# A change to a kernel

A Trainium2 kernel in raw Bass. Each change is traced through the code before it is run; then its result is given, and at the end why.

## The inputs

From the reference program:

~~~python
kernel_name = 'mk_gps_d2_gnn_r16_1d46fa'
~~~

The reference program's inputs, by name, type and shape:

~~~text
x: float32 [3125, 256]
src: int32 [100000]
dst: int32 [100000]
L0_gnn_W_ae: float32 [256, 512]
L0_gnn_b_ae: float32 [512]
L0_gnn_W1: float32 [512, 512]
L0_gnn_b1: float32 [512]
L0_gnn_W2: float32 [512, 256]
L0_gnn_b2: float32 [256]
L0_mix_Wq: float32 [256, 256]
L0_mix_Wkv: float32 [512, 256]
L0_mix_Wproj: float32 [256, 256]
L0_mix_bproj: float32 [256]
L0_ffn_W_gat: float32 [256, 16]
L0_ffn_att_src: float32 [4, 4]
L0_ffn_att_dst: float32 [4, 4]
L0_ffn_b_gat: float32 [16]
L0_ffn_ln_gamma: float32 [16]
L0_ffn_ln_beta: float32 [16]
L0_ffn_W1: float32 [4, 256, 512]
L0_ffn_b1: float32 [4, 512]
L0_ffn_W2: float32 [4, 512, 256]
L0_ffn_b2: float32 [4, 256]
L0_ffn_edge_index: int32 [2, 65536]
L1_gnn_W1: float32 [256, 256]
L1_gnn_W2: float32 [256, 256]
L1_mix_Wqkv: float32 [768, 256]
L1_mix_bqkv: float32 [768]
L1_mix_Wproj: float32 [256, 256]
L1_mix_bproj: float32 [256]
L1_mix_temperature: float32 [1, 8, 1, 1]
L1_ffn_Wr: float32 [256, 8]
L1_ffn_br: float32 [8]
L1_ffn_W1: float32 [8, 256, 256]
L1_ffn_b1: float32 [8, 256]
L1_ffn_g1: float32 [8, 256]
L1_ffn_be1: float32 [8, 256]
L1_ffn_m1: float32 [8, 256]
L1_ffn_v1: float32 [8, 256]
L1_ffn_W2: float32 [8, 256, 256]
L1_ffn_b2: float32 [8, 256]
L1_ffn_g2: float32 [8, 256]
L1_ffn_be2: float32 [8, 256]
L1_ffn_m2: float32 [8, 256]
L1_ffn_v2: float32 [8, 256]
L1_ffn_Wo: float32 [8, 256, 256]
L1_ffn_bo: float32 [8, 256]
~~~

## The kernel

This version passes the check below. Parts that the changes do not touch are left out, as marked.

~~~python
from contextlib import ExitStack, contextmanager
import concourse.bass as bass
from concourse import mybir
ALU = mybir.AluOpType
ACT = mybir.ActivationFunctionType
F32 = mybir.dt.float32
F32R = mybir.dt.float32r
BF16 = mybir.dt.bfloat16
FP16 = mybir.dt.float16
I32 = mybir.dt.int32
I16 = mybir.dt.int16
AX = mybir.AxisListType
RMAX = bass.bass_isa.ReduceOp.max
ds = bass.ds
N = 3125
C = 256
T = 25
P = N // T
G = 5
TG = T // G
NG = TG * P
HALVES = ((0, 313), (313, 312))
HID = 512
# ... lines 24 to 29 left out
HEADS = 8
DH = C // HEADS
# ... lines 32 to 40 left out
LISTROWS = ELIST // SLOTS + 125 + 1
# ... lines 42 to 44 left out
PIECE = 16
# ... lines 46 to 57 left out
HROW = 16
# ... lines 59 to 70 left out
def graph_kernel(nc, a, out):
    with ExitStack() as top:
        part_sems = []
        def sem(name):
            part_sems.append(nc.alloc_semaphore(name=name))
            return part_sems[-1]
# ... lines 77 to 84 left out
        ps = top.enter_context(nc.psum_tensor("ps", [128, 8, 512], F32))
# ... lines 86 to 100 left out
        dinv = keep("dinv", [P, T])
# ... lines 102 to 111 left out
        class Steps:
            def __init__(self, eng, finished):
                self.eng, self.sem, self.base, self.n = eng, finished, 0, 0
            def __call__(self, ins, by_itself=False):
                self.n += 1
                ins.then_inc(self.sem, 1)
                if by_itself:
                    alone(self.eng, self.sem, self.base + self.n)
                else:
                    self.eng.wait_ge(self.sem, self.base + self.n)
            def late(self, ins, behind):
                self.n += 1
                ins.then_inc(self.sem, 1)
                alone(self.eng, self.sem, self.base + self.n - behind)
            def settle(self):
                self.eng.wait_ge(self.sem, self.base + self.n)
            @contextmanager
            def loop(self, count, each):
                base, n = self.base, self.n
                with self.eng.Fori(0, count) as i:
                    self.base, self.n = i * each + (base + n), 0
                    yield i
                    assert self.n == each, self.n
                if isinstance(count, int):
                    self.base, self.n = base, n + count * each
                else:
                    self.base, self.n = count * each + (base + n), 0
# ... lines 139 to 141 left out
        def load_all(eng, loads, landed):
            for dst, src in loads:
                eng.dma_start(dst, src).then_inc(landed, 16)
            eng.wait_ge(landed, 16 * len(loads))
        def row(name):
            return a[name].rearrange("(a n) -> a n", a=1)
        def rows(name, n):
            return a[name].partition_broadcast(n)
        def column_chunks(name):
            return a[name].rearrange("(c p) -> p c", p=128)
        def weight(ap):
            return ap.rearrange("(c p) n -> p c n", p=128)
# ... lines 154 to 171 left out
        with ExitStack() as phase:
            def s(name, shape, dt=F32):
                return phase.enter_context(nc.sbuf_tensor(name, shape, dt))
# ... lines 175 to 181 left out
            with ExitStack() as prep, nc.Block() as block:
# ... lines 183 to 218 left out
                dve_step = sem("prep_dve")
# ... lines 220 to 231 left out
                rows_out = sem("prep_rows_out")
# ... lines 233 to 540 left out
        class FoldedWeights:
# ... lines 542 to 552 left out
            def load(self, sp):
                with nc.allow_non_contiguous_dma(reason="biases as columns"):
                    for dst, src in ((self.w_ae, weight(a["L0_gnn_W_ae"])), (self.b_ae, column_chunks("L0_gnn_b_ae")),
                                     (self.w1, weight(a["L0_gnn_W1"]))):
                        sp.dma_start(dst[:], src).then_inc(self.landed, 16)
# ... lines 558 to 585 left out
        with sorting, nc.Block() as block:
# ... lines 587 to 658 left out
            dve_step = sem("places_dve")
# ... lines 660 to 794 left out
            def _(act):
                folded.evict(act)
                with act.Fori(0, PIECES // 2) as two:
                    for i in range(2):
                        piece = two * 2 + i
                        alone(act, counted, piece + 3)
                        nc.scalar.activation(chunk_counts[:, 0:OWN, ds(piece * PIECE, PIECE)],
                                             ps[:, 4 + i, 0:PIECE * OWN].rearrange("p (c d) -> p d c", d=OWN),
                                             ACT.Copy).then_inc(counts_out, 1)
                for f in range(OWN // FIVE):
                    act.wait_ge(scanned, f + 1)
                    nc.scalar.activation(upto_hi[:, f * FIVE:(f + 1) * FIVE, :].rearrange("p d c -> p (d c)"),
                                         upto[f % 2][:], ACT.Copy).then_inc(hi_out, 1)
# ... lines 808 to 811 left out
                def make_slots(piece, i, four):
                    act.wait_ge(act_slots, piece * (PIECE // 2) + (PIECE + four * 2))
                    for k in range(2):
                        c = four * 4 + 2 * k + 1
                        nc.scalar.activation(slot_sq[:, k, :], row_iota[:, 0:SLOTS], ACT.Square, bias=slot_of[i][:, c:c + 1],
                                             scale=-1.0).then_inc(slots_squared, 1)
                    for k in range(2):
# ... lines 819 to 821 left out
                        nc.scalar.activation(slot_hot[:, c % RING, :], slot_sq[:, k, :], ACT.Relu,
                                             bias=code[:, ds(piece * PIECE + c, 1)],
                                             scale=neg_code[:, ds(piece * PIECE + c, 1)]).then_inc(act_slots, 1)
# ... lines 825 to 848 left out
                nc.scalar.activation(list_codes, psflat[:, 6 * 512:6 * 512 + LISTROWS], ACT.Copy).then_inc(codes_out, 1)
                act.wait_ge(list_back, 1)
                whole = LISTROWS // 128
                nc.scalar.activation(list_turned[:, 0:whole, :].rearrange("p r s -> p (r s)"), psflat[:, 0:whole * 128],
                                     ACT.Copy).then_inc(list_back_out, 1)
                nc.scalar.activation(list_turned[0:LISTROWS % 128, whole, :], psflat[0:LISTROWS % 128, whole * 128:whole * 128 + 128],
                                     ACT.Copy).then_inc(list_back_out, 1)
            @block.vector
            def _(dve):
# ... lines 858 to 924 left out
                def pick(piece, i):
# ... lines 926 to 932 left out
                    step(nc.vector.tensor_tensor(pos[i][:], pos[i][:], ps[:, 4 + i, PIECE * OWNX:PIECE * (OWNX + 1)],
                                                 ALU.subtract))
                    dve.sem_inc(pos_made, 1)
                    step(nc.vector.tensor_scalar(row_of[i][:], pos[i][:], -(SLOTS - 1) / 2, 1.0 / SLOTS, ALU.add, ALU.mult))
                    step(nc.vector.tensor_scalar(row_of[i][:], row_of[i][:], ROUND, ROUND, ALU.add, ALU.subtract))
# ... lines 938 to 955 left out
                with step.loop(PIECES // 2 - 1, 14) as two:
# ... lines 957 to 966 left out
                step(nc.vector.tensor_scalar(most[:], most[:], ROUND, ROUND, ALU.add, ALU.subtract))
# ... lines 968 to 971 left out
                whole = LISTROWS // 128
                step(nc.vector.tensor_copy(list_rows[:, 0:whole, :], list_turned[:, 0:whole, :].bitcast(I16)))
                step(nc.vector.tensor_copy(list_rows[0:LISTROWS % 128, whole, :],
                                           list_turned[0:LISTROWS % 128, whole, :].bitcast(I16)))
                dve.sem_inc(list_ready, 1)
        class Parts:
            def __init__(self, tag, stack, width=C):
# ... lines 979 to 984 stand in the diff
                step(nc.vector.tensor_copy(third(0), whole))
                step(nc.vector.tensor_tensor(left, whole, third(0), ALU.subtract))
                step(nc.vector.tensor_copy(third(1), left))
                return nc.vector.tensor_tensor(third(2), left, third(1), ALU.subtract)
            def write(self, step, j, t, rows):
                whole = self.whole[:, ds(t, 1), 0:C].rearrange("p t c -> p (t c)")
                step(nc.vector.tensor_scalar(whole, rows, dinv[:, ds(t, 1)], None, ALU.mult))
                return self.split(step, whole, self.left[:, j, :],
                                  lambda i: self.thirds[:, ds(t, 1), i, 0:C].rearrange("p t c -> p (t c)"))
            def write_scales(self, step):
                step(nc.vector.tensor_copy(self.whole[:, :, C], dinv[:]))
                step(self.split(step, self.whole[:, :, C], self.left[:, 0, 0:T], lambda i: self.thirds[:, :, i, C]))
        def layer_norm(tag, xnT, parts=None, spill=False, pool_program=None, load=None):
            with ExitStack() as phase, nc.Block() as block:
                def s(name, shape, dt=F32):
                    return phase.enter_context(nc.sbuf_tensor(f"{tag}_{name}", shape, dt))
# ... lines 1001 to 1007 left out
                if parts:
                    parts.buffers(tag, phase)
                spilled = sem(f"{tag}_spilled")
                dve_step = sem(f"{tag}_dve")
# ... lines 1012 to 1016 left out
                first_out = sem(f"{tag}_first_third")
                whole_out = sem(f"{tag}_whole")
                left_out = sem(f"{tag}_left")
                second_out = sem(f"{tag}_second_third")
                third_out = sem(f"{tag}_last_third")
                def scaled(t):
                    return parts.whole[:, t, 0:C]
                def third(i, t):
                    return parts.thirds[:, t, i, 0:C]
                @block.vector
                def _(dve):
                    step = Steps(dve, dve_step)
                    step(nc.vector.tensor_tensor(neg_mean[:], stats[:, :, 1], stats[:, :, 4], ALU.add))
                    step(nc.vector.tensor_tensor(diff[:], stats[:, :, 1], stats[:, :, 4], ALU.subtract))
# ... lines 1031 to 1037 left out
                    if parts and parts.width > C:
                        parts.write_scales(step)
                    for t in range(T + 2 if parts else 0):
                        if t < T:
                            dve.wait_ge(transposed, t + 1)
                            if t >= TG:
                                dve.wait_ge(whole_out, t - TG + 1)
                            nc.vector.tensor_scalar(xs[:, t % TG, :], xres[:, t, :], neg_mean[:, t:t + 1],
                                                    rstd[:, t:t + 1], ALU.add, ALU.mult).then_inc(xs_ready, 1)
                        if 1 <= t <= T:
                            b = t - 1
                            dve.wait_ge(first_out, b + 1)
                            if b >= TG:
                                dve.wait_ge(third_out, b - TG + 1)
                            nc.vector.scalar_tensor_tensor(parts.left[:, b % TG, :], xs[:, b % TG, :], dinv[:, b:b + 1],
                                                           third(0, b), ALU.mult, ALU.subtract).then_inc(left_out, 1)
                        if t >= 2:
                            b = t - 2
                            dve.wait_ge(left_out, b + 1)
                            dve.wait_ge(second_out, b + 1)
                            nc.vector.tensor_tensor(third(2, b), parts.left[:, b % TG, :], third(1, b),
                                                    ALU.subtract).then_inc(third_out, 1)
# ... lines 1060 to 1080 left out
                def _(act):
# ... lines 1082 to 1084 left out
                    for t in range(T + 1 if parts else 0):
                        if t < T:
                            act.wait_ge(xs_ready, t + 1)
                            nc.scalar.activation(third(0, t), xs[:, t % TG, :], ACT.Copy,
                                                 scale=dinv[:, t:t + 1]).then_inc(first_out, 1)
                            nc.scalar.activation(scaled(t), xs[:, t % TG, :], ACT.Copy,
                                                 scale=dinv[:, t:t + 1]).then_inc(whole_out, 1)
                        if t >= 1:
                            b = t - 1
                            act.wait_ge(left_out, b + 1)
                            nc.scalar.activation(third(1, b), parts.left[:, b % TG, :],
                                                 ACT.Copy).then_inc(second_out, 1)
                            act.wait_ge(transposed, b + (TG + 1))
                            nc.scalar.activation(xnT[:, :, b * P:(b + 1) * P],
                                                 ps[:, b % TG, 0:2 * P].rearrange("p (c n) -> p c n", c=2),
                                                 ACT.Copy).then_inc(copied, 1)
                    if not parts:
                        with act.Fori(0, G) as g:
                            for j in range(TG):
                                t = g * TG + j
                                alone(act, transposed, t + (TG + 1))
                                nc.scalar.activation(xnT[:, :, ds(t * P, P)],
                                                     ps[:, j, 0:2 * P].rearrange("p (c n) -> p c n", c=2),
                                                     ACT.Copy).then_inc(copied, 1)
# ... lines 1109 to 1121 left out
        class TilesAhead:
# ... lines 1123 to 1125 left out
            def load(self, sp):
                for t, b in enumerate(self.near):
                    sp.dma_start(b[:, 0:N], adjacency[t, :, :]).then_inc(self.landed[t], 16)
        def aggregate_feed(tag, phase, parts, ahead, given=()):
# ... lines 1130 to 1180 left out
        def aggregate_and_transpose(tag, parts, aggT, sT, ahead):
            width = C + 1
            with ExitStack() as phase, nc.Block() as block:
# ... lines 1184 to 1210 left out
                def _(act):
                    act.sem_inc(taken, TG)
                    with act.Fori(0, G) as g:
                        for j in range(TG):
                            t = g * TG + j
                            alone(act, summed, t + (TG + 1))
                            nc.scalar.activation(rowsb[:, j, 0:width], ps[0:P, j, 0:width], ACT.Copy,
                                                 scale=dinv[:, ds(t, 1)]).then_inc(taken, 1)
# ... lines 1219 to 1231 left out
        def aggregate_parts_and_transpose(tag, parts, aggT, ahead):
            with ExitStack() as phase, nc.Block() as block:
                sync, begin, tensor, pad, summed, taken = aggregate_feed(tag, phase, parts, ahead)
# ... lines 1235 to 1257 left out
                def _(dve):
# ... lines 1259 to 1261 left out
                    with dve.Fori(0, G) as g:
                        for j in range(TG):
                            t = g * TG + j
                            dve.wait_ge(summed, t + (TG + 1))
                            nc.vector.tensor_scalar(rowsb[:, j, :], ps[0:P, j, 0:C], dinv[:, ds(t, 1)], None,
# ... lines 1267 to 1269 left out
                                                  ps[:, 5 + j % 3, 0:2 * P].rearrange("p (c n) -> p c n", c=2)
                                                  ).then_inc(copied, 1)
        with ExitStack() as layer:
            aggT = layer.enter_context(nc.sbuf_tensor("aggT0", [128, 2, N], F32))
            spare = layer.enter_context(nc.sbuf_tensor("spare0", [128, WIDE], F32))
            sT = spare[0:1, 0:N]
# ... lines 1276 to 1305 stand in the diff
                        pe.wait_ge(landed, 32)
                        with pe.Fori(0, G) as g:
                            piece = 0
                            for first, n in HALVES:
                                for m in range(4):
                                    pe.wait_ge(piece_out, g * 8 + (piece + 1))
                                    o = ps[:, piece % 2, 0:n]
                                    cols = slice(m * 128, (m + 1) * 128)
                                    for c in range(2):
                                        nc.tensor.matmul(o, folded.w[:, c, cols], aggT[:, c, ds(g * NG + first, n)],
                                                         start=(c == 0), stop=False)
# ... lines 1317 to 1324 stand in the diff
                                                            w2[:, c, :], start=(c == 0), stop=(c == 3))
                                last.then_inc(rows_done, 1)
                    @block.scalar
                    def _(act):
                        act.wait_ge(landed, 32)
                        act.sem_inc(piece_out, 2)
                        with act.Fori(0, G) as g:
                            piece = 0
                            for first, n in HALVES:
                                for m in range(4):
                                    act.wait_ge(piece_done, g * 8 + (piece + 1))
# ... lines 1336 to 1350 stand in the diff
                    b2 = phase.enter_context(nc.sbuf_tensor("gcn_b2", [P, C], F32))
                    pre = phase.enter_context(nc.sbuf_tensor("gcn_pre", [P, TG, C], F32))
                    sig = phase.enter_context(nc.sbuf_tensor("gcn_sig", [P, TG, C], F32))
                    b2_landed = sem("gcn_b2_landed")
                    xn_landed = sem("xn0_landed")
                    sig_ready = sem("gcn_sig_ready")
                    added = sem("gcn_added")
# ... lines 1358 to 1362 left out
                    def _(dve):
# ... lines 1364 to 1366 left out
                        with dve.Fori(0, G) as g:
                            for j in range(TG):
                                t = g * TG + j
                                dve.wait_ge(summed, t + (TG + 1))
                                nc.vector.scalar_tensor_tensor(pre[:, j, :], ps[0:P, j, 0:C], dinv[:, ds(t, 1)], b2[:],
# ... lines 1372 to 1376 left out
                    def _(act):
                        act.dma_start(b2[:], rows("L0_gnn_b2", P)).then_inc(b2_landed, 16)
# ... lines 1379 to 1387 left out
            with ExitStack() as mix:
# ... lines 1389 to 1391 left out
                with ExitStack() as phase, nc.Block() as block:
                    def s(name, shape, dt=F32):
                        return phase.enter_context(nc.sbuf_tensor(name, shape, dt))
# ... lines 1395 to 1462 left out
                    def _(act):
                        act.wait_ge(masked, 7)
                        for t in range(T):
                            j = t % TG
                            act.wait_ge(kv_done, t + 1)
                            nc.scalar.activation(kneg[:, j, :], ps[0:P, 2 + t % 4, 0:C], ACT.Relu,
                                                 scale=-1.0).then_inc(k_neg_out, 1)
                            nc.scalar.activation(vx[:, j, :, 0:128],
                                                 ps[0:P, 2 + t % 4, C:2 * C].rearrange("p (a n) -> p a n", a=2),
                                                 ACT.Copy).then_inc(kv_out, 1)
                            act.wait_ge(k_neg_out, t + 1)
                            nc.scalar.activation(kex[:, j, :], kneg[:, j, :], ACT.Exp, scale=-1.0).then_inc(kv_out, 1)
                            for piece in q_after[t]:
                                n = Q_PIECES[piece][1]
                                act.wait_ge(q_done, piece + 1)
                                nc.scalar.activation(neg[:, piece % 4, 0:n], ps[:, piece % 2, 0:n], ACT.Relu,
                                                     scale=-1.0).then_inc(q_neg_out, 1)
                                act.wait_ge(q_neg_out, piece + 1)
                                nc.scalar.activation(ex[:, piece % 4, 0:n], neg[:, piece % 4, 0:n], ACT.Exp,
                                                     scale=-1.0).then_inc(q_exp_out, 1)
# ... lines 1483 to 1500 left out
                with ExitStack() as phase, nc.Block() as block:
                    def s(name, shape, dt=F32):
                        return phase.enter_context(nc.sbuf_tensor(name, shape, dt))
# ... lines 1504 to 1509 left out
                    dve_step = sem("proj0_dve")
# ... lines 1511 to 1514 left out
                    rows_done = sem("proj0_rows")
                    biased = sem("proj0_biased")
                    rows_out = sem("proj0_rows_out")
# ... lines 1518 to 1528 left out
                    def _(pe):
                        for i in range(T + 4):
# ... lines 1531 to 1548 left out
                            if t >= 0:
# ... lines 1550 to 1552 left out
                                if t >= 4:
                                    pe.wait_ge(rows_out, t - 3)
# ... lines 1555 to 1557 left out
                                last.then_inc(rows_done, 1)
                    @block.scalar
                    def _(act):
                        for t in range(T):
                            act.wait_ge(turned, t + 1)
                            if t >= TG:
                                act.wait_ge(rows_done, t - TG + 1)
                            nc.scalar.activation(attT[:, t % TG, :, :].rearrange("p c n -> p (c n)"),
                                                 ps[:, 2 + t % 2, 0:2 * P], ACT.Copy).then_inc(attT_out, 1)
                    @block.vector
                    def _(dve):
                        step = Steps(dve, dve_step)
                        for i in range(T + 6):
# ... lines 1571 to 1583 left out
                            if 0 <= t < T:
                                dve.wait_ge(biased, t // TG + 1)
                                dve.wait_ge(rows_done, t + 1)
                                nc.vector.tensor_tensor(xres[:, t, :], ps[0:P, 4 + t % 4, 0:C], xres[:, t, :],
                                                        ALU.add).then_inc(rows_out, 1)
                            t = i - 6
                            if t >= 0:
                                dve.wait_ge(rows_out, t + 1)
# ... lines 1592 to 1595 left out
        with ExitStack() as layer:
            xnT = layer.enter_context(nc.sbuf_tensor("xnT1", [128, 2, N], F32))
            layer_norm("ln1", xnT)
            first_w1 = layer.enter_context(nc.sbuf_tensor("ew1_0", [128, 2, HID], F32))
            first_w2 = layer.enter_context(nc.sbuf_tensor("ew2_0", [128, 4, C], F32))
# ... lines 1601 to 1603 left out
            def load_expert(sp, e, w1, w2):
                sp.dma_start(w1[:], weight(a["L0_ffn_W1"][e, :, :])).then_inc(w_landed[e % 2], 16)
                sp.dma_start(w2[:], weight(a["L0_ffn_W2"][e, :, :])).then_inc(w_landed[e % 2], 16)
            table_thirds = layer.enter_context(nc.sbuf_tensor("table_thirds", [P, 3, TIERS, HROW, MIDS], BF16))
            with ExitStack() as phase, nc.Block() as block:
                def s(name, shape, dt=F32):
                    return phase.enter_context(nc.sbuf_tensor(name, shape, dt))
# ... lines 1611 to 1615 left out
                left = s("table_left", [P, T, HROW])
                landed = sem("gat_landed")
                piece_done = sem("gat_piece")
                piece_out = sem("gat_piece_out")
                turned = sem("gat_turned")
                turned_out = sem("gat_turned_out")
                dve_step = sem("gat_dve")
# ... lines 1623 to 1693 left out
            with ExitStack() as routed:
                sums_got = routed.enter_context(nc.sbuf_tensor("sums_got", [128, OWN, ACCS], F32))
                with ExitStack() as phase, nc.Block() as block:
                    def s(name, shape, dt=F32):
                        return phase.enter_context(nc.sbuf_tensor(name, shape, dt))
# ... lines 1699 to 1774 left out
                    rows_out = sem("exp0_rows_out")
# ... lines 1776 to 1804 left out
                    dve_step = sem("att_dve")
# ... lines 1806 to 2089 left out
                    w1 = [first_w1, s("ew1_1", [128, 2, HID])]
                    w2 = [first_w2, s("ew2_1", [128, 4, C])]
                    b1 = s("eb1", [128, EXPERTS0, 4])
# ... lines 2093 to 2098 left out
                    piece_out = sem("exp0_piece_out")
                    rows_done = sem("exp0_rows")
                    rows_stored = [sem(f"exp0_stored{j}") for j in range(TG)]
                    @block.sync
                    def _(sp):
                        def load(e):
                            load_expert(sp, e, w1[e % 2], w2[e % 2])
                        with nc.allow_non_contiguous_dma(reason="biases as columns"):
                            sp.dma_start(b2, a["L0_ffn_b2"].rearrange("e c -> (e c)").partition_broadcast(3)
                                         ).then_inc(b2_landed, 16)
                            sp.dma_start(b1[:], a["L0_ffn_b1"].rearrange("e (c p) -> p e c", p=128)).then_inc(b1_landed, 16)
# ... lines 2110 to 2161 left out
                    def _(pe):
                        def piece_of(e, i, g, piece):
                            first, n = HALVES[piece // 4]
                            m = piece % 4
                            pe.wait_ge(piece_out, (g + e * G) * 8 + (piece + 1))
# ... lines 2167 to 2170 left out
                        def row_of(e, i, g, j):
                            run = g + e * G
                            if j == 0:
                                pe.wait_ge(piece_out, run * 8 + 10)
# ... lines 2175 to 2181 left out
                            last.then_inc(rows_done, 1)
# ... lines 2183 to 2243 left out
                    def _(act):
# ... lines 2245 to 2248 left out
                        act.sem_inc(piece_out, 2)
                        act.sem_inc(rows_out, TG)
# ... lines 2251 to 2253 left out
                        def expert(e, start, stop, after_piece=None, after_row=None):
                            with act.Fori(start, stop) as g:
                                piece = 0
                                for first, n in HALVES:
                                    for m in range(4):
                                        alone(act, piece_done, g * 8 + (e * (8 * G) + piece + 1))
                                        nc.scalar.activation(hT[:, m, first:first + n], ps[:, piece % 2, 0:n], ACT.Gelu,
                                                             bias=b1[:, e:e + 1, m]).then_inc(piece_out, 1)
# ... lines 2262 to 2264 left out
                                for j in range(TG):
# ... lines 2266 to 2272 left out
                                    alone(act, rows_done, g * TG + (e * T + j + 1))
                                    nc.scalar.activation(y, ps[0:P, Y_BANK[j], 0:C], ACT.Copy).then_inc(rows_out, 1)
                        def keep_key(b):
                            alone(act, key_back, b + 2)
                            alone(act, key_stored, b * 16 + 16)
                            nc.scalar.activation(key_turned[:], ps[0:TURNED, 7, 0:128], ACT.Copy).then_inc(key_out, 1)
# ... lines 2279 to 2300 left out
                        def gate_steps(rows):
                            if rows == 0:
                                act.wait_ge(var_ready, 1)
                                nc.scalar.activation(gstd, gvar, ACT.Sqrt).then_inc(std_ready, 1)
                            if rows == 3:
                                act.wait_ge(marks_ready, 1)
                                nc.scalar.activation(odds, odds, ACT.Exp).then_inc(odds_ready, 1)
                        act.wait_ge(picks_over, 1)
                        expert(3, 0, 3)
                        expert(3, 3, 4, after_row=gate_steps)
                        expert(3, 4, G)
        end_part()
        with ExitStack() as layer:
            scaled = ExitStack()
# ... lines 2315 to 2323 stand in the diff
                with ExitStack() as phase, nc.Block() as block:
# ... lines 2325 to 2342 stand in the diff
                        pe.wait_ge(landed, 32)
                        with pe.Fori(0, G) as g:
                            piece = 0
                            for first, n in HALVES:
                                for m in range(2):
                                    pe.wait_ge(piece_out, g * 4 + (piece + 1))
                                    for c in range(2):
                                        last = nc.tensor.matmul(ps[:, piece % 2, 0:n], w1[:, c, m * 128:(m + 1) * 128],
                                                                aggT[:, c, ds(g * NG + first, n)],
# ... lines 2352 to 2359 stand in the diff
                                                            start=(c == 0), stop=(c == 1))
                                last.then_inc(rows_done, 1)
                    @block.scalar
                    def _(act):
                        act.sem_inc(piece_out, 2)
                        with act.Fori(0, G) as g:
                            piece = 0
                            for first, n in HALVES:
                                for m in range(2):
                                    act.wait_ge(piece_done, g * 4 + (piece + 1))
# ... lines 2370 to 2384 stand in the diff
                @block.tensor
                def _(pe):
                    tensor(pe, begin(pe))
                @block.vector
                def _(dve):
                    pad(dve)
                    dve.sem_inc(taken, TG)
                    with dve.Fori(0, G) as g:
                        for j in range(TG):
# ... lines 2394 to 2396 left out
                            nc.vector.scalar_tensor_tensor(x_t, ps[0:P, j, 0:C], dinv[:, ds(t, 1)], x_t,
                                                           ALU.mult, ALU.add).then_inc(taken, 1)
            scaled.close()
            u = layer.enter_context(nc.sbuf_tensor("u1", [P, T, C], F32))
            xnT = layer.enter_context(nc.sbuf_tensor("xnT2_again", [128, 2, N], F32))
            with ExitStack() as mix:
# ... lines 2403 to 2422 left out
                AHEAD_TILES = 5
                EARLY_TILES = 4
                SPLIT_TILES = 5
                thirds = m("q_thirds", [P, AHEAD_TILES, HEADS, 3, DH], BF16)
# ... lines 2427 to 2432 left out
                def split(step, t, signal, done):
                    at = t % AHEAD_TILES
                    q_t = u[:, t, 0:C].rearrange("p (h d) -> p h d", h=HEADS)
                    step(nc.gpsimd.tensor_copy(thirds[:, at, :, 0, :], q_t))
                    step(nc.gpsimd.tensor_tensor(less[:], q_t, thirds[:, at, :, 0, :], ALU.subtract))
                    step(nc.gpsimd.tensor_copy(thirds[:, at, :, 1, :], less[:]))
                    nc.gpsimd.tensor_tensor(half_rows[:, at, :, :], q_t[:, :, 0:HALF], q_t[:, :, HALF:DH],
                                            ALU.mult).then_inc(signal, 1)
                    nc.gpsimd.tensor_tensor(thirds[:, at, :, 2, :], less[:], thirds[:, at, :, 1, :],
                                            ALU.subtract).then_inc(signal, 1)
# ... lines 2443 to 2471 left out
                with ExitStack() as phase, nc.Block() as block:
                    def s(name, shape, dt=F32):
                        return phase.enter_context(nc.sbuf_tensor(name, shape, dt))
# ... lines 2475 to 2509 left out
                    dve_step = sem("mix1_dve")
# ... lines 2511 to 2585 left out
                    def _(pe):
# ... lines 2587 to 2607 left out
                        for t in range(T):
# ... lines 2609 to 2613 left out
                            parts = ((4 + t % 2 * 2, slice(0, 2 * C)), (5 + t % 2 * 2, slice(2 * C, 3 * C)))
# ... lines 2615 to 2648 left out
                    def _(act):
# ... lines 2650 to 2668 left out
                        for quad in range(2):
                            act.wait_ge(kv_turned, 1 + quad)
                            nc.scalar.activation(w_main[:, quad, 0, :], ps[:, 4 + quad, 0:128], ACT.Copy,
                                                 scale=factors[:, 0:1])
# ... lines 2673 to 2740 left out
                    def s(name, shape, dt=F32):
                        return phase.enter_context(nc.sbuf_tensor(name, shape, dt))
# ... lines 2743 to 2984 left out
                with ExitStack() as phase, nc.Block() as block:
                    def s(name, shape, dt=F32):
                        return phase.enter_context(nc.sbuf_tensor(name, shape, dt))
# ... lines 2988 to 2990 left out
                    rows_done = sem("proj1_rows")
                    biased = sem("proj1_biased")
                    rows_out = sem("proj1_rows_out")
# ... lines 2994 to 3025 left out
        with ExitStack() as layer:
            xnT = layer.enter_context(nc.sbuf_tensor("xnT3", [128, 2, N], F32))
            shares = layer.enter_context(nc.sbuf_tensor("shares", [P, T, EXPERTS1], F32))
            norm_scale = layer.enter_context(nc.sbuf_tensor("norm_scale", [128, 2, EXPERTS1, 2], F32))
# ... lines 3030 to 3049 left out
            with ExitStack() as phase, nc.Block() as block:
                def s(name, shape, dt=F32):
                    return phase.enter_context(nc.sbuf_tensor(name, shape, dt))
# ... lines 3053 to 3060 left out
                piece_out = sem("router_piece_out")
                turned = sem("router_turned")
                turned_out = sem("router_turned_out")
                dve_step = sem("router_dve")
# ... lines 3065 to 3131 left out
            with ExitStack() as phase, nc.Block() as block:
                def s(name, shape, dt=F32):
                    return phase.enter_context(nc.sbuf_tensor(name, shape, dt))
                w1, w2, wo = ([first, s(f"{n}_1", [128, 2, C])] for n, first in zip(("f1", "f2", "fo"), f_first))
# ... lines 3136 to 3141 left out
                piece_out = sem("exp1_piece_out")
                rows_done = sem("exp1_rows")
                rows_out = sem("exp1_rows_out")
                @block.sync
                def _(sp):
                    def load(i, e):
                        for buf, name in ((w1, "W1"), (w2, "W2"), (wo, "Wo")):
                            sp.dma_start(buf[i][:], a[f"L1_ffn_{name}"][e, :, :].rearrange("e (c p) n -> p (e c) n", p=128)
                                         ).then_inc(w_landed[i], 16)
# ... lines 3151 to 3257 left out
~~~

## The check

Each version is built for the chip and then run in the instruction-level simulator with its race detector on. The run must end, and the outputs must be finite and agree with the reference within bounds. A version can fail by a data race, a semaphore race, a deadlock, NaN or inf, wrong values, a read of memory that it has not written, or a refusal by the build. The simulator fills memory that was never written with NaN and refuses most reads of bytes that still belong to an earlier tile.

## Change 1, to the kernel above

~~~diff
--- before.py
+++ after.py
@@ -979,6 +979,8 @@
                 self.width = width
                 self.whole = stack.enter_context(nc.sbuf_tensor(f"{tag}_u", [P, T, width], F32))
                 self.thirds = stack.enter_context(nc.sbuf_tensor(f"{tag}_u_thirds", [P, T, 3, width], BF16))
+            def third(self, i, t):
+                return self.thirds[:, ds(t, 1), i, 0:C].rearrange("p t c -> p (t c)")
             def buffers(self, tag, stack):
                 self.left = stack.enter_context(nc.sbuf_tensor(f"{tag}_u_left", [P, TG, C], F32))
             def split(self, step, whole, left, third):
@@ -1276,30 +1278,37 @@
             with ExitStack() as conv:
                 near = [conv.enter_context(nc.sbuf_tensor(f"near0_{b}", [128, WIDE], F32)) for b in range(2)]
                 ahead_a, ahead_b = TilesAhead("agg0a", near), TilesAhead("agg0b", near)
+                b1 = conv.enter_context(nc.sbuf_tensor("gcn_b1", [128, 4], F32))
+                w2 = conv.enter_context(nc.sbuf_tensor("gcn_w2", [128, 4, C], F32))
+                landed = sem("mlp0_landed")
+                def load_ahead(sp):
+                    ahead_a.load(sp)
+                    with nc.allow_non_contiguous_dma(reason="biases as columns"):
+                        sp.dma_start(b1[:], column_chunks("L0_gnn_b1")).then_inc(landed, 16)
+                    sp.dma_start(w2[:], weight(a["L0_gnn_W2"])).then_inc(landed, 16)
                 with ExitStack() as first:
                     parts = Parts("agg0", first, C + 1)
                     with ExitStack() as norm:
                         layer_norm("ln0", norm.enter_context(nc.sbuf_tensor("xnT0", [128, 2, N], F32)), parts=parts,
-                                   spill=True, load=ahead_a.load)
+                                   spill=True, load=load_ahead)
                     aggregate_and_transpose("agg0a", parts, aggT, sT, ahead_a)
                 parts = Parts("gcn", conv)
                 with ExitStack() as phase, nc.Block() as block:
                     def s(name, shape, dt=F32):
                         return phase.enter_context(nc.sbuf_tensor(name, shape, dt))
                     parts.buffers("mlp0", phase)
-                    b1 = s("gcn_b1", [128, 4])
-                    w2 = s("gcn_w2", [128, 4, C])
                     h1T = s("h1T", [128, 4, NG])
-                    landed = sem("mlp0_landed")
                     piece_done = sem("mlp0_piece")
                     piece_out = sem("mlp0_piece_out")
                     rows_done = sem("mlp0_rows")
                     rows_out = sem("mlp0_rows_out")
-                    dve_step = sem("mlp0_dve")
+                    whole_out = sem("mlp0_whole")
+                    first_out = sem("mlp0_first_third")
+                    left_out = sem("mlp0_left")
+                    second_out = sem("mlp0_second_third")
+                    third_out = sem("mlp0_last_third")
                     @block.sync
                     def _(sp):
-                        with nc.allow_non_contiguous_dma(reason="biases as columns"):
-                            load_all(sp, ((b1[:], column_chunks("L0_gnn_b1")), (w2[:], weight(a["L0_gnn_W2"]))), landed)
                         ahead_b.load(sp)
                     @block.tensor
                     def _(pe):
@@ -1317,8 +1326,8 @@
                                     nc.tensor.matmul(o, folded.b[0:1, cols], sT[0:1, ds(g * NG + first, n)],
                                                      start=False, stop=True).then_inc(piece_done, 1)
                                     piece += 1
-                            pe.wait_ge(piece_out, g * 8 + 10)
                             for j in range(TG):
+                                pe.wait_ge(piece_out, g * 8 + (6 if (j + 1) * P <= HALVES[0][1] else 10))
                                 pe.wait_ge(rows_out, g * TG + (j + 1))
                                 for c in range(4):
                                     last = nc.tensor.matmul(ps[0:P, 2 + j, 0:C], h1T[:, c, j * P:(j + 1) * P],
@@ -1336,15 +1345,39 @@
                                     nc.scalar.activation(h1T[:, m, first:first + n], ps[:, piece % 2, 0:n], ACT.Sigmoid,
                                                          bias=b1[:, m:m + 1]).then_inc(piece_out, 1)
                                     piece += 1
+                            for j in range(TG + 1):
+                                t = g * TG + j
+                                if j < TG:
+                                    act.wait_ge(rows_done, t + 1)
+                                    nc.scalar.activation(parts.third(0, t), ps[0:P, 2 + j, 0:C], ACT.Copy,
+                                                         scale=dinv[:, ds(t, 1)]).then_inc(first_out, 1)
+                                if j > 0:
+                                    act.wait_ge(left_out, t)
+                                    nc.scalar.activation(parts.third(1, t - 1), parts.left[:, j - 1, :],
+                                                         ACT.Copy).then_inc(second_out, 1)
                     @block.vector
                     def _(dve):
                         dve.sem_inc(rows_out, TG)
-                        step = Steps(dve, dve_step)
-                        with step.loop(G, 4 * TG) as g:
-                            for j in range(TG):
+                        with dve.Fori(0, G) as g:
+                            for j in range(TG + 1):
                                 t = g * TG + j
-                                dve.wait_ge(rows_done, t + 1)
-                                parts.write(step, j, t, ps[0:P, 2 + j, 0:C]).then_inc(rows_out, 1)
+                                if j < TG:
+                                    dve.wait_ge(rows_done, t + 1)
+                                    nc.vector.tensor_scalar(parts.whole[:, ds(t, 1), 0:C].rearrange("p t c -> p (t c)"),
+                                                            ps[0:P, 2 + j, 0:C], dinv[:, ds(t, 1)], None,
+                                                            ALU.mult).then_inc(whole_out, 1)
+                                    dve.wait_ge(whole_out, t + 1)
+                                    dve.wait_ge(first_out, t + 1)
+                                    nc.vector.tensor_tensor(parts.left[:, j, :],
+                                                            parts.whole[:, ds(t, 1), 0:C].rearrange("p t c -> p (t c)"),
+                                                            parts.third(0, t), ALU.subtract).then_inc(left_out, 1)
+                                    dve.sem_inc(rows_out, 1)
+                                if j > 0:
+                                    dve.wait_ge(left_out, t)
+                                    dve.wait_ge(second_out, t)
+                                    nc.vector.tensor_tensor(parts.third(2, t - 1), parts.left[:, j - 1, :],
+                                                            parts.third(1, t - 1), ALU.subtract).then_inc(third_out, 1)
+                        dve.wait_ge(third_out, T)
                 xnT = aggT
                 with ExitStack() as phase, nc.Block() as block:
                     sync, begin, tensor, pad, summed, taken = aggregate_feed("agg0b", phase, parts, ahead_b, [spare])
@@ -2315,9 +2348,16 @@
             near = [scaled.enter_context(nc.sbuf_tensor(f"near1_{b}", [128, WIDE], F32)) for b in range(2)]
             ahead_a, ahead_b = TilesAhead("agg1a", near), TilesAhead("agg1b", near)
             parts = Parts("gnn1", scaled)
+            w1 = scaled.enter_context(nc.sbuf_tensor("gnn1_w1", [128, 2, C], F32))
+            w2 = scaled.enter_context(nc.sbuf_tensor("gnn1_w2", [128, 2, C], F32))
+            landed = sem("mlp1_landed")
+            def load_ahead(sp):
+                ahead_a.load(sp)
+                sp.dma_start(w1[:], weight(a["L1_gnn_W1"])).then_inc(landed, 16)
+                sp.dma_start(w2[:], weight(a["L1_gnn_W2"])).then_inc(landed, 16)
             with ExitStack() as norm:
                 layer_norm("ln2", norm.enter_context(nc.sbuf_tensor("xnT2", [128, 2, N], F32)), parts=parts, spill=True,
-                           load=ahead_a.load)
+                           load=load_ahead)
             with ExitStack() as conv:
                 aggT = conv.enter_context(nc.sbuf_tensor("aggT1", [128, 2, N], F32))
                 aggregate_parts_and_transpose("agg1a", parts, aggT, ahead_a)
@@ -2325,18 +2365,18 @@
                     def s(name, shape, dt=F32):
                         return phase.enter_context(nc.sbuf_tensor(name, shape, dt))
                     parts.buffers("mlp1", phase)
-                    w1 = s("gnn1_w1", [128, 2, C])
-                    w2 = s("gnn1_w2", [128, 2, C])
                     hT = s("gnn1_hT", [128, 2, NG])
-                    landed = sem("mlp1_landed")
-                    dve_step = sem("mlp1_dve")
+                    whole_out = sem("mlp1_whole")
+                    first_out = sem("mlp1_first_third")
+                    left_out = sem("mlp1_left")
+                    second_out = sem("mlp1_second_third")
+                    third_out = sem("mlp1_last_third")
                     piece_done = sem("mlp1_piece")
                     piece_out = sem("mlp1_piece_out")
                     rows_done = sem("mlp1_rows")
                     rows_out = sem("mlp1_rows_out")
                     @block.sync
                     def _(sp):
-                        load_all(sp, ((w1[:], weight(a["L1_gnn_W1"])), (w2[:], weight(a["L1_gnn_W2"]))), landed)
                         ahead_b.load(sp)
                     @block.tensor
                     def _(pe):
@@ -2352,8 +2392,8 @@
                                                                 start=(c == 0), stop=(c == 1))
                                     last.then_inc(piece_done, 1)
                                     piece += 1
-                            pe.wait_ge(piece_out, g * 4 + 6)
                             for j in range(TG):
+                                pe.wait_ge(piece_out, g * 4 + (4 if (j + 1) * P <= HALVES[0][1] else 6))
                                 pe.wait_ge(rows_out, g * TG + (j + 1))
                                 for c in range(2):
                                     last = nc.tensor.matmul(ps[0:P, 2 + j, 0:C], hT[:, c, j * P:(j + 1) * P], w2[:, c, :],
@@ -2370,15 +2410,39 @@
                                     nc.scalar.activation(hT[:, m, first:first + n], ps[:, piece % 2, 0:n],
                                                          ACT.Relu).then_inc(piece_out, 1)
                                     piece += 1
+                            for j in range(TG + 1):
+                                t = g * TG + j
+                                if j < TG:
+                                    act.wait_ge(rows_done, t + 1)
+                                    nc.scalar.activation(parts.third(0, t), ps[0:P, 2 + j, 0:C], ACT.Copy,
+                                                         scale=dinv[:, ds(t, 1)]).then_inc(first_out, 1)
+                                if j > 0:
+                                    act.wait_ge(left_out, t)
+                                    nc.scalar.activation(parts.third(1, t - 1), parts.left[:, j - 1, :],
+                                                         ACT.Copy).then_inc(second_out, 1)
                     @block.vector
                     def _(dve):
                         dve.sem_inc(rows_out, TG)
-                        step = Steps(dve, dve_step)
-                        with step.loop(G, 4 * TG) as g:
-                            for j in range(TG):
+                        with dve.Fori(0, G) as g:
+                            for j in range(TG + 1):
                                 t = g * TG + j
-                                dve.wait_ge(rows_done, t + 1)
-                                parts.write(step, j, t, ps[0:P, 2 + j, 0:C]).then_inc(rows_out, 1)
+                                if j < TG:
+                                    dve.wait_ge(rows_done, t + 1)
+                                    nc.vector.tensor_scalar(parts.whole[:, ds(t, 1), 0:C].rearrange("p t c -> p (t c)"),
+                                                            ps[0:P, 2 + j, 0:C], dinv[:, ds(t, 1)], None,
+                                                            ALU.mult).then_inc(whole_out, 1)
+                                    dve.wait_ge(whole_out, t + 1)
+                                    dve.wait_ge(first_out, t + 1)
+                                    nc.vector.tensor_tensor(parts.left[:, j, :],
+                                                            parts.whole[:, ds(t, 1), 0:C].rearrange("p t c -> p (t c)"),
+                                                            parts.third(0, t), ALU.subtract).then_inc(left_out, 1)
+                                    dve.sem_inc(rows_out, 1)
+                                if j > 0:
+                                    dve.wait_ge(left_out, t)
+                                    dve.wait_ge(second_out, t)
+                                    nc.vector.tensor_tensor(parts.third(2, t - 1), parts.left[:, j - 1, :],
+                                                            parts.third(1, t - 1), ALU.subtract).then_inc(third_out, 1)
+                        dve.wait_ge(third_out, T)
             with ExitStack() as phase, nc.Block() as block:
                 sync, begin, tensor, pad, summed, taken = aggregate_feed("agg1b", phase, parts, ahead_b)
                 block.sync(sync)
~~~

### Trace

1. The diff, hunk by hunk.
 - Parts: new method `third(i, t)`, a view of `thirds`.
 - Layer 0 setup: `b1` (16 bytes), `w2` (4096 bytes) and `landed` move from the mlp0 phase to `conv`. `load_ahead` issues them after `ahead_a.load` inside ln0.
 - mlp0 semaphores: `dve_step` goes; whole, first, left, second and third semaphores arrive. `load_all` leaves SP.
 - mlp0 PE: the single wait `g * 8 + 10` becomes a wait per row, 6 or 10.
 - mlp0 ACT: a row loop reads banks 2 to 6 and writes third 0, then third 1 from `left`.
 - mlp0 DVE: writes `whole`, `left` and third 2.
 - Layer 1: the same edits for mlp1, with `w1` and `w2` (2048 bytes each) and row waits of 4 or 6.

2. Does `third` name the right bytes? It returns `thirds[:, ds(t, 1), i, 0:C]` flattened, which is what `write` passes to `split`. Both MLP parts ("gcn", "gnn1") have width 256. The last `t - 1` is 4*5+5-1 = 24, and `third(1, t - 1)` is reached only for j > 0, so the lowest index is 0. Bounds hold.

3. Are the weights landed before use? mlp0 has two increments of 16 on `landed`. PE has `pe.wait_ge(landed, 32)` and ACT has `act.wait_ge(landed, 32)` before its first bias read. Only the full total meets 32, so the shared semaphore is safe. In mlp1 PE waits for 32 and the Relu takes no bias. The removed SP wait protected nothing on SP: `ahead_b.load` fills `near`, whose agg-a readers belong to an earlier block. `load_ahead` is handed to `layer_norm` before `w1`, `w2` or `landed` is bound again, so its closure sees the right tensors. The line of `layer_norm` that calls `load` is left out; its argument takes `sp` in both versions.

4. Space. Layer 0 holds 4112 more bytes during ln0, agg0a and agg0b; layer 1 holds 4096 more during its phases. The adjacency ring, `WIDE` and the kept tensors are left out, so the total cannot be formed. The move adds nothing to the MLP phases themselves. A residual risk remains.

5. Do the earlier row waits cover `h1T`? (j+1)*125 is 125, 250, 375, 500, 625, so j = 0 and 1 use the short wait. `piece_out` starts at 2, and the first four activations write m = 0..3 of columns 0:313, giving g*8+6. Rows 0 and 1 read columns 0:250. Row 2 reads 250:375 and waits for g*8+10, all eight. In mlp1 two activations per half give 4, and four give 6. While row 0 runs, ACT may write columns 313:625, which are disjoint. The next group's writes to `h1T` wait for `piece_done`, raised by matmuls behind the row matmuls; the Trainium skill's TensorE page says that matmuls complete in program order. Closed.

6. DVE and ACT, g = 0, j = 0: `rows_done` = 1. DVE writes `whole[0]` and waits `whole_out` 1. ACT writes third(0,0), `first_out` 1. DVE subtracts into `left[0]`, `left_out` 1. At j = 1, ACT waits `rows_done` 2, makes third(0,1), waits `left_out` 1 and makes third(1,0). DVE makes left(1), then waits `left_out` 1 and `second_out` 1 and writes third(2,0). At j = 5, t = 5, both finish row 4 with value 5. Group 2 runs t from 10 to 15 in the same way. In the last group t ends at 25, and all counts end at 25, matching `dve.wait_ge(third_out, T)`.

7. Can these waits form a cycle? ACT trip j needs left(t-1), which needs first(t-1). DVE's wait for second(t-1) comes after its own left(t), and ACT makes second(t-1) after first(t) without needing left(t). PE may run ahead into pieces 0 and 1 of g+1, then waits for `piece_out`; it has already issued all five rows of g, so ACT's row loop can finish first. Row (g, j) needs `rows_out` g*5+j+1, given by group g-1, which ACT finishes before the pieces of g. No cycle.

8. When may PE rewrite bank 2+j? `dve.sem_inc(rows_out, 1)` is a sequencer increment and says nothing of unfinished instructions by itself. Before it DVE waits `whole_out` t+1 (its own PSUM read is over) and `first_out` t+1 (ACT's read is over). The subtraction still in flight reads SBUF only. PE at g = 1, j = 0 waits for 6 = 5 initial + 1, so both readers of bank 2 are done. Each semaphore has one incrementing engine, so no wait can be met by another engine's increment.

9. Is `left[:, j]` free at t+5? ACT's read is closed by `second_out`. DVE's own read for third(2, t) is followed by a later `whole` instruction and a wait on its increment before the rewrite. For t = 4, that read is in trip 5, and group 1 begins with `whole[5]` and `wait_ge(whole_out, 6)`. VectorE is strict FIFO by the Trainium skill's TensorE page, and the later increment comes from an engine instruction behind the read. The old path ordered this through `rows_out` and PE; the new one does so through `whole_out`. `layer_norm` waits on `third_out` explicitly here. A detector that refused to infer completion of the earlier instruction would object, but the FIFO path carries the order.

10. Bank sharing: after `rows_done` t+1, ACT's `activation(parts.third(0, t), ps[0:P, 2 + j, 0:C]` and DVE's `tensor_scalar(... ps[0:P, 2 + j, 0:C]` may read the same bank together. The Trainium skill's PSUM page says that ScalarE and VectorE reads of one bank and quadrant at once raise a collision on silicon. That is a real hardware hazard. In the simulator, both are reads of unchanged bytes and values cannot differ; whether its detector counts a read against a read is not shown by the printed lines. This stays the main doubt.

11. Legality and values: ACT reads fp32 PSUM and writes bf16 SBUF with a `[P,1]` scale; DVE's second operation has two SBUF inputs starting at partition 0. Third 0 is the rounded product, and `left` subtracts exactly what was stored, so the three parts still sum to `whole`, even if ACT and DVE differ slightly in the product. `third_out` is waited on before the block ends; the last ACT write is covered by `second_out` 25.

12. Weighing: counts, buffer reuse and weight loads all close. The riskiest new access is the paired read of bank 2+j. Against PE it is closed by `dve.wait_ge(first_out, t + 1)` before `dve.sem_inc(rows_out, 1)`; between the two readers nothing orders it. Next come the unseen space total and the own-engine reuse of `left`. The forecast is a pass, with a PSUM bank conflict as the leading alternative.

Verdict before the run: it passes the check (chance of passing: 70 in 100).

### Result

The version failed with a data race.

~~~text
PsumBankConflict: PSUM bank conflict (core 0): DVE READ(ps) and the earlier Activation READ(ps) both use PSUM bank 2, partitions 0-31, and nothing orders them: the earlier instruction is Activation instruction #1546 and engine DVE is only synchronized with Activation instructions through #1543.
Prior Instruction I-6682 : ACT Activation out=[dt.bfloat16@gcn_u_thirds_set:R[Activation_tmp_6680][[19200, 125], [1, 256]]] in=[dt.float32@ps_set+1024:[[4096, 125], [1, 256]], 0, dt.float32@dinv_set:R[Activation_tmp_6674][[25, 125], [1, 1]], 0] func=ActivationFunctionType.Copy  update:S[mlp0_first_third]++1
Current Instruction I-6800 : DVE TensorScalarPtr out=[dt.float32@gcn_u_set:R[DVE_tmp_6798][[6400, 125], [1, 256]]] in=[dt.float32@ps_set+1024:[[4096, 125], [1, 256]], dt.float32@dinv_set:R[DVE_tmp_6803][[25, 125], [1, 1]]] op0=AluOpType.mult reverse0=False op1=AluOpType.bypass reverse1=False apply_transpose=False is_tensor_scalar_addr=False is_scalar_tensor_tensor=False is_tensor_tensor_scan=False negate_second_output=False  update:S[mlp0_whole]++1
~~~

## Trying a fix

Step 10 found this fault. `ps_set+1024` is bank 2: Activation #1546 fills `parts.third(0, t)`, the DVE TensorScalarPtr fills `parts.whole`, and `rows_done` releases both reads. A repair can order them: ACT can wait for `whole_out`, in mlp0 and in its mlp1 twin.

~~~diff
--- before.py
+++ after.py
@@ -1350,4 +1350,5 @@
                                 if j < TG:
                                     act.wait_ge(rows_done, t + 1)
+                                    act.wait_ge(whole_out, t + 1)
                                     nc.scalar.activation(parts.third(0, t), ps[0:P, 2 + j, 0:C], ACT.Copy,
                                                          scale=dinv[:, ds(t, 1)]).then_inc(first_out, 1)
@@ -2415,4 +2416,5 @@
                                 if j < TG:
                                     act.wait_ge(rows_done, t + 1)
+                                    act.wait_ge(whole_out, t + 1)
                                     nc.scalar.activation(parts.third(0, t), ps[0:P, 2 + j, 0:C], ACT.Copy,
                                                          scale=dinv[:, ds(t, 1)]).then_inc(first_out, 1)
~~~

The count t + 1 is reached when DVE's read of row t is complete, so ACT's read follows it. DVE makes `whole` of row t after finishing only `second_out` t - 1, which ACT supplies one trip earlier, so no cycle forms. PE still waits until both reads are over. Buffers are unchanged and the build already succeeded. The remaining risk is a fault hidden later, chiefly the reuse of `left` on DVE. Chance of passing: 88 in 100.

The patched version passed the check.

The run confirms that the added wait clears the conflict and that nothing later fails; the patched version was not run on a chip. It cures the fault and gives up the overlap of the two PSUM reads. The mlp1 hunk was not tested alone. "finishing only `second_out` t - 1" is false: DVE has also waited for `first_out` t, and for row j = 0 after the first group the `second_out` count is t.

## Why change 1 failed

The Trainium skill's PSUM page gives the rule: two engines on one bank and quadrant at the same time collide, reads against reads included. A chip can be harmed too whenever the two reads meet: that page reports PSUM_COLLISION, status 1004 and mostly wrong data for colliding readers. Before the change DVE's `parts.write` alone read these row banks in the two MLP blocks, so no second reader had to be ordered.

The trace in hindsight. Step 10 went wrong at its last turn. It found that nothing orders the two reads and cited the PSUM page, then argued that "both are reads of unchanged bytes and values cannot differ" and left the detector's view open. Step 12 turned that open point into a forecast of a pass. The assumption was that a conflict needs a write. The list of failures given for the check names a data race without saying that one side must be a write, and the cited page counts reads against reads, with wrong data for the readers, so the finding should have decided the forecast. Both `wait_ge(rows_done, t + 1)` lines and the late `first_out` wait showed it before the run.

Step 8 is right about PE against the two readers, but covers only that pairing. The counts in step 6 hold. The reuse of `left` in step 9 is unchanged in the patched version, which still orders it through `whole_out`, and the check raised nothing there; that says nothing certain of a chip.

To carry over. When a change makes one engine access a PSUM bank and quadrant that another engine also accesses, even at other columns, check that a wait or a chain of waits orders the two accesses, since two reads at the same time collide as a read and a write do. A shared wait on the producer does not order the two readers.
